# A change to a kernel

A Trainium2 kernel in raw Bass. Each change is traced through the code before it is run; then its result is given, and at the end why.

## The inputs

From the reference program:

~~~python
kernel_name = 'mk_xattn_ffn_d1_seqx_r2_1772a6'
~~~

The reference program's inputs, by name, type and shape:

~~~text
x: float32 [4, 2048, 512]
ctx_1024: float32 [4, 154, 512]
L0_xattn_Wq: float32 [1024, 512]
L0_xattn_Wk: float32 [512, 512]
L0_xattn_Wv: float32 [256, 512]
L0_xattn_Wo: float32 [512, 512]
L0_xattn_lam: float32 []
L0_xattn_g: float32 [512]
L0_ffn_ln1_g: float32 [512]
L0_ffn_ln1_b: float32 [512]
L0_ffn_w1: float32 [2048, 512]
L0_ffn_b1: float32 [2048]
L0_ffn_ln2_g: float32 [2048]
L0_ffn_ln2_b: float32 [2048]
L0_ffn_w2: float32 [512, 2048]
L0_ffn_b2: float32 [512]
~~~

## The kernel

This version passes the check below. Parts that the changes do not touch are left out, as marked.

~~~python
import math
from contextlib import ExitStack
import concourse.bass as bass
from concourse import mybir
F32 = mybir.dt.float32
F16 = mybir.dt.float16
ALU = mybir.AluOpType
ACT = mybir.ActivationFunctionType
AX = mybir.AxisListType
P = 128
D = 512
KD = D // P
BATCH, T, S = 4, 2048, 154
H, KV, DH = 16, 8, 32
HID = 2048
JH = HID // P
TB = 512
TT = TB // P
NBLK = BATCH * T // TB
BLK_PER_BATCH = T // TB
UNITS = 2 * H
KUNITS = 2 * KV
QM = UNITS * DH // P
UPT = P // DH
SR = S - P
SPAD = P + DH
STK = 3 * DH
STKM = STK + 3
# ... lines 29 to 32 left out
VC = DH + 1
EPS = 1e-5
LAMBDA_INIT = 0.8 - 0.6 * math.exp(-0.3 * 12)
UPB = 3
TBLK = -(-UNITS // UPB)
# ... lines 38 to 44 stand in the diff
LN1_ROWS_AT = {2: (0,), 3: (1,), 4: (2,), 5: (3,)}
X_HI_AT = {6: (0,), 7: (1,), 8: (2,), 9: (3,)}
X_LO_AT = {7: (0,), 8: (1,), 9: (2,), 10: (3,)}
def tokens(text):
    return [(w[0], int(w[1:])) for w in text.split()]
PE_PROLOGUE = tokens("x0 q0 q1 q2 a0 q3 m0 q4 m1 q5 t0 t1 m2 q6 t2 m3 q7 t3 m4 t4 t5 m5 t6 t7 m6 t8 t9 m7 t10 t11 m8 t12 t13 "
                     "m9 t14 t15 m10 n0")
DVE_PROLOGUE = tokens("x0 a0 t0 t1 t2 t3 m0 t4 t5 m1 t6 t7 m2 t8 m3 t9 t10 m4 t11 m5 t12 t13 m6 t14 t15 m7 m8 m9 m10 n0 n1")
ACT_PROLOGUE = tokens("x0 q0 q1 a0 q2 s0 q3 q4 q5 t0 t1 q6 t2 q7 t3 t4 t5 t6 t7 t8 t9 t10 t11 t12 t13 t14 t15")
POOL_PROLOGUE = tokens("q0 q1 p0 q2 q3 p1 q4 q5 p2 q6 q7 p3")
FIRST = tokens("r1 w0 s0 b0 w1 s1 x1 w2 v0 w3 s2 q0 w4 v1 w5 s3 w6 v2 w7 s4 q1 t0 w8 v3 w9 s5 q2 w10 v4 s6 t1 w11 v5 s7 q3 w12 v6 t2 "
               "w13 v7 w14 w15")
# ... lines 57 to 68 left out
def key_unit(slot):
    u = UPT * ORDER[slot // UPT] + slot % UPT
    return u // H * KV + (u % H) // (H // KV)
# ... lines 72 to 74 left out
def wait(eng, sem, c, per, k):
    if isinstance(c, int) and c * per + k <= 0:
        return
    eng.wait_ge(sem, c * per + k)
# ... lines 79 to 83 left out
def build(nc, x, ctx, wq, wk, wv, wo, lam, g, ln1_g, ln1_b, w1, b1, ln2_g, ln2_b, w2, b2, out):
    x_blk = x.rearrange("b t d -> (b t) d").rearrange("(c s p) d -> c p s d", s=TT, p=P)
    out_blk = out.rearrange("b t d -> (b t) d").rearrange("(c s p) d -> c p s d", s=TT, p=P)
    k_store = nc.dram_tensor("k_store", (STKM, KUNITS, BATCH, SPAD), F16, kind="Internal").ap()
    v_store = nc.dram_tensor("v_store", (BATCH, P, 2 * (KV * DH + QM // 2 * P)), F16, kind="Internal").ap()
    VM = KV * DH
    with ExitStack() as es:
        def sb(name, shape, dt):
            return es.enter_context(nc.sbuf_tensor(name, shape, dt))
        def sem(name):
            return es.enter_context(nc.semaphore(name))
        ps = es.enter_context(nc.psum_tensor("ps", [P, 8, 512], F32))
        B_SREST, B_Q, B_O, B_L = 4, 5, 6, 7
        def row_bank(c, tb):
            return (B_O, B_L, 0, 1)[tb % row_banks(c)]
# ... lines 99 to 105 stand in the diff
            if c == 1 and n == 0:
                return B_Q
            return (B_L, B_Q, B_Q, B_Q, B_L, 0, 1, 0)[n]
        B_H = 4
        wqT_hi, wqT_lo = sb("wqT_hi", [P, KD, 2 * H * DH], F16), sb("wqT_lo", [P, KD, 2 * H * DH], F16)
# ... lines 111 to 127 left out
        g2_row, out_const = sb("g2_row", [P, D], F32), sb("out_const", [P, D], F32)
        k_att = sb("k_att", [P, KUNITS, SPAD], F16)
# ... lines 130 to 136 left out
        stack = stack_raw[:].bitcast(F16).rearrange("p (u t) -> p u t", u=UNITS)
# ... lines 138 to 152 left out
        probs = probs_raw.rearrange("p (b n t) -> p b n t", b=2, n=5)
# ... lines 154 to 162 left out
        x_res = x_res_raw.rearrange("p (s d) -> p s d", s=TT)
# ... lines 164 to 178 left out
        p_split = [p16[:], attn_raw[:, 3 * TB:8 * TB].bitcast(F16).rearrange("p (e n t) -> p e n t", e=2, n=5)]
# ... lines 180 to 212 left out
        scale_g, shift_g = sb("scale_g", [P, TT], F32), sb("shift_g", [P, TT], F32)
        s_ident0, s_ident, s_consts = sem("ident_zero"), sem("ident_ready"), sem("consts_ready")
        s_vec, s_vect, s_vecc = sem("vectors_loaded"), sem("vectors_transposed"), sem("vectors_copied")
        s_w = [sem(f"ffn_weights_loaded{n}") for n in range(W_PIECES)]
        s_stage = [sem(f"stage_loaded{n}") for n in range(NSTG)]
        s_tile, s_tile_hi, s_tile_out = sem("tile_transposed"), sem("tile_hi"), sem("tile_out")
        s_gcol = sem("g_scaled")
        s_kv, s_k_hi, s_k_lo = sem("kv_product"), sem("k_hi"), sem("k_lo")
        s_kst, s_vst = sem("k_stored"), [sem(f"v_stored{b}") for b in range(BATCH)]
        s_krst, s_vhi, s_vnew = sem("key_rows_stored"), sem("v_scaled_and_hi"), sem("v_new")
        s_vones, s_sones, s_sone_row = sem("v_ones"), sem("stack_ones"), sem("stack_ones_stored")
        s_krows, s_v0 = sem("key_rows"), sem("v_cleared")
        s_aabs = sem("abs_summed_by_scalar")
        s_abs, s_abssum, s_scale = sem("abs_summed"), sem("abs_total"), sem("scale_step")
        s_round, s_sign, s_ternT, s_ternC = (sem(n) for n in (
            "weights_rounded", "sign_ready", "ternary_transposed", "ternary_copied"))
        s_w2 = sem("w2_transposed")
        s_b1ln, s_l2, s_pick, s_lnrow, s_lncopy, s_spread, s_bias, s_rows = (sem(n) for n in (
            "b1ln_split", "ln2_split", "pick_ready", "ln2_product", "ln2_copied", "ln2_spread", "bias_ready", "rows_ready"))
        s_xin, s_xres, s_katt, s_vatt = (sem(n) for n in (
            "x_in_loaded", "x_res_loaded", "k_att_loaded", "v_att_loaded"))
        s_st1, s_ag1, s_var1, s_rstd1, s_xhat1 = (sem(n) for n in (
            "ln1_stats", "ln1_aggr", "ln1_var", "ln1_rstd", "ln1_rows"))
        s_off1 = sem("ln1_offsets")
        s_xt, s_xt_hi, s_xt_lo = sem("x_transposed"), sem("x_hi"), sem("x_lo")
        s_xr_hi, s_xr32, s_xr_lo, s_xd = sem("x_rows_hi"), sem("x_rows_f32"), sem("x_rows_lo"), sem("x_rows_transposed")
        s_q, s_q_hi, s_q_lo = sem("q_product"), sem("q_hi"), sem("q_lo")
        s_pair_seen = sem("q_pair_seen")
        s_qst = [sem("even_pair_stacked"), sem("odd_pair_stacked")]
# ... lines 242 to 249 stand in the diff
        s_ast, s_aag, s_amq = sem("attn_stats"), sem("attn_aggr"), sem("attn_mean_square")
        s_var2, s_rstd2, s_rsc = sem("rms_var"), sem("rms_rstd"), sem("rms_scaled")
        s_wo, s_mid, s_st2, s_ag2, s_var3, s_rstd3, s_xhat2 = (sem(n) for n in (
            "out_projected", "mid_ready", "ln2_stats", "ln2_aggr", "ln2_var", "ln2_rstd", "ln2_rows"))
        s_ht, s_ht_hi, s_ht_lo = sem("h_transposed"), sem("h_hi"), sem("h_lo")
        s_f1, s_gelu, s_gsq, s_gg_hi, s_gg_lo, s_acc = (sem(n) for n in (
            "hidden", "gelu", "gelu_square", "gelu_hi", "gelu_lo", "gelu_summed"))
        s_f2, s_sums, s_gln, s_rstd4, s_const = (sem(n) for n in (
            "ffn_out", "gelu_sums", "gelu_ln_step", "gelu_rstd", "const_added"))
        s_stored = [sem(f"out_stored{tt}") for tt in range(TT)]
        s_gstep, s_gscaled = sem("gelu_ln_small_step"), sem("gelu_ln_scaled")
# ... lines 261 to 266 left out
        KGRP = [(m, pair) for m in range(KUNITS * DH // P) for pair in range(BATCH // 2)]
# ... lines 268 to 328 left out
        def _(sp):
# ... lines 330 to 351 left out
            def load_keys(b):
                if b:
                    wait(sp, s_s, b * BLK_PER_BATCH, 2 * QM, 0)
                sp.dma_start(k_att[0:STKM], k_store[:, :, b, :]).then_inc(s_katt, 16)
            def load_values(b):
                if b:
                    wait(sp, s_pv, b * BLK_PER_BATCH, QM, 0)
                hi, lo, rest_hi, rest_lo = (v_store[b][:, n0:n1] for n0, n1 in (
                    (0, VM), (VM, 2 * VM), (2 * VM, 2 * VM + MR * DH), (2 * VM + MR * DH, 2 * VM + 2 * MR * DH)))
                sp.dma_start(v_main[:, :, 0:DH], hi.rearrange("p (h d) -> p h d", d=DH)).then_inc(s_vatt, 16)
                sp.dma_start(v_main_lo, lo.rearrange("p (h d) -> p h d", d=DH)).then_inc(s_vatt, 16)
                sp.dma_start(v_rest.rearrange("p m i c -> p (m i) c")[:, :, 0:DH],
                             rest_hi.rearrange("p (h d) -> p h d", d=DH)).then_inc(s_vatt, 16)
                sp.dma_start(v_rest_lo.rearrange("p m i d -> p (m i d)"), rest_lo).then_inc(s_vatt, 16)
            def load_x_in(c):
                if c <= 2:
                    wait(sp, s_xt, c, TT, 0)
# ... lines 369 to 376 stand in the diff
                sp.dma_start_transpose(ternary_out(n)[0], sign_tile(n)).then_inc(s_w2, 16)
            def load_x_res(c, tt):
                if c:
                    wait(sp, s_stored[tt], c, 16, 0)
                sp.dma_start(x_res[:, tt, :], x_blk[c][:, tt, :]).then_inc(s_xres, 16)
            def stack_queries(c, p, before):
                wait(sp, s_q_lo, c, QM, 2 * p + 2)
                if before is not None:
                    sp.sem_inc(s_pair_seen, 1)
                    wait(sp, s_s, before, 2 * QM, 4 * p + 4)
                for i in range(UPT if c else UPT // 2):
                    slots = stack[:, PAIR * p:PAIR * (p + 1), :].rearrange("p (n i) t -> p n i t", n=2)
                    for c3, e in enumerate((0, 1, 0)):
                        sp.dma_start(slots[DH * c3:DH * c3 + DH, :, i, :],
                                     q_pair[p % 2][DH * i:DH * i + DH, :, e, :]).then_inc(s_qst[p % 2], 16)
# ... lines 392 to 397 left out
            def transpose_attn(c, mp):
                wait(sp, s_att_lo, c, KD, mp + 1)
                if c == 0 and mp == 0:
                    sp.wait_ge(s_xt, 2 * TT)
                sp.dma_start_transpose(attn16[:, mp, :, :].rearrange("p e (a t) -> p (e a) t", a=TT),
                                       attn_nat.rearrange("p e t -> p (e t)")).then_inc(s_attT, 16)
            def stack_maxima(c):
                wait(sp, s_nmc, c, 1, 1)
                for e in range(2):
                    sp.dma_start(stack[STK + e:STK + e + 1, :, :],
                                 negmaxT[UNITS * e:UNITS * (e + 1), :]).then_inc(s_nmst, 16)
            def store(c, tt):
                wait(sp, s_out, c, TT, tt + 1)
                sp.dma_start(out_blk[c][:, tt, :], x_res[:, tt, :]).then_inc(s_stored[tt], 16)
            def iteration(i):
                if i:
                    store(i - 1, 0)
                    for tt in range(1, TT):
                        store(i - 1, tt)
                        load_x_res(i, tt - 1)
                    load_x_res(i, TT - 1)
                if i == 0:
                    for p, (n0, n1) in enumerate(((0, 9), (9, 12))):
                        for n in range(n0, n1):
                            transpose_ternary(JH + n)
                        transpose_attn(0, p)
                        stack_queries(1, p, 0)
                    transpose_ternary(JH + 12)
                elif i + 1 < NBLK:
                    for p in range(QATT // 2):
                        transpose_attn(i, p)
                if i + 1 < NBLK and (i + 1) % BLK_PER_BATCH == 0:
                    load_keys((i + 1) // BLK_PER_BATCH)
                if i + 1 < NBLK:
                    transpose_attn(i, KD - 2)
                if i + 2 < NBLK:
                    load_x_in(i + 2)
                if i == 0:
                    for n in range(13, JH):
                        transpose_ternary(JH + n)
                if i + 1 < NBLK:
                    transpose_attn(i, KD - 1)
                if i + 1 < NBLK and (i + 1) % BLK_PER_BATCH == 0:
                    load_values((i + 1) // BLK_PER_BATCH)
                if i + 1 < NBLK:
                    for p in range(0 if i else QATT // 2, QM // 2):
                        stack_queries(i + 1, p, i)
                    if i + 2 < NBLK:
                        transpose_rows(i + 2)
                    stack_maxima(i + 1)
                else:
                    for mp in range(KD):
                        transpose_attn(i, mp)
            setup()
            for p in range(QM // 2):
                stack_queries(0, p, None)
                if p == 1:
                    sp.wait_ge(s_sones, 1)
                    sp.dma_start(stack[STKM - 1:STKM, :, :], stack_ones).then_inc(s_sone_row, 16)
# ... lines 457 to 459 left out
            for tt in range(TT):
                load_x_res(0, tt)
            stack_maxima(0)
            for i in range(NBLK):
                iteration(i)
            for tt in range(TT):
                store(NBLK - 1, tt)
            for tt in range(TT):
                sp.wait_ge(s_stored[tt], NBLK * 16)
        @block.gpsimd
        def _(pool):
            def store_keys(m):
                pool.wait_ge(s_k_lo, 2 * m + 2)
                for c3, e in enumerate((0, 0, 1)):
# ... lines 474 to 476 left out
            def setup():
# ... lines 478 to 484 left out
                for b in range(BATCH):
                    pool.dma_start(k_store[STK:STKM, :, b, :], kshift).then_inc(s_krst, 16)
                for m in range(KUNITS // UPT):
                    store_keys(m)
            def stack_queries(p):
                wait(pool, s_q_lo, 0, QM, 2 * p + 2)
                slots = stack[:, PAIR * p:PAIR * (p + 1), :].rearrange("p (n i) t -> p n i t", n=2)
                for i in range(UPT // 2, UPT):
                    for c3, e in enumerate((0, 1, 0)):
                        pool.dma_start(slots[DH * c3:DH * c3 + DH, :, i, :],
                                       q_pair[p % 2][DH * i:DH * i + DH, :, e, :]).then_inc(s_qst0[p % 2], 16)
# ... lines 496 to 501 left out
            def power_half(c, n):
                cols = slice(n * TT // 2, (n + 1) * TT // 2)
                wait(pool, s_var3, c, 2, n + 1)
                pool.tensor_tensor(rstd[:, 2, cols], var[:, 2, cols], neghalf[:, cols], ALU.pow).then_inc(s_rstd3, 1)
            def q_lo(c, n):
                wait(pool, s_q_hi, c, QM, n + 1)
# ... lines 508 to 524 stand in the diff
                    wait(pool, s_sums, c, 1, 0)
                    wait(pool, s_pv, c, QM, QM)
                    for e, src in ((0, gelu_t), (1, gsq_t)):
                        ins = pool.tensor_tensor(acc[:, e, :], src[:, 0, :], src[:, 1, :], ALU.add)
                else:
                    wait(pool, s_acc, c, JH - 1, j - 1)
                    for e, src in ((0, gelu_t), (1, gsq_t)):
                        ins = pool.tensor_tensor(acc[:, e, :], acc[:, e, :], src[:, j % NG, :], ALU.add)
                ins.then_inc(s_acc, 1)
            def iteration(i):
                ahead, ahead2 = i < NBLK - 1, i < NBLK - 2
                for what, n in ATTEND if i else FIRST:
                    if what == "r":
                        power(0, s_var1, s_rstd1, n)
# ... lines 539 to 546 stand in the diff
                power_half(i, 0)
                if ahead:
                    q_lo(i + 1, QATT)
# ... lines 550 to 553 left out
                if ahead:
                    for n in range(QATT + 1, QM):
# ... lines 556 to 566 left out
                elif what == "p":
                    stack_queries(n)
            for i in range(NBLK):
# ... lines 570 to 575 stand in the diff
                act.wait_ge(s_consts, 1)
                for n, (_, rows, kind, at) in enumerate(tiles):
                    act.wait_ge(s_tile, n + 1)
                    bank = ps[:, n % 4, :].rearrange("p (k r) -> p k r", k=KD)
                    if kind == "ctx":
                        b, r = at
                        act.copy(ctxT[:, :, b, r:r + rows], bank[:, :, 0:rows]).then_inc(s_tile_hi, 1)
                    elif kind in ("wk", "wv"):
                        dst = wkT if kind == "wk" else wvT
                        act.copy(dst[:, :, at * P:(at + 1) * P], bank).then_inc(s_tile_hi, 1)
# ... lines 586 to 593 left out
                    for g in keys_beside(n):
# ... lines 595 to 599 left out
                        act.copy(k16[:, m, 0, 2 * pair:2 * pair + 2, 0:S], src).then_inc(s_k_hi, 1)
# ... lines 601 to 623 left out
            def x_hi(c, tts=range(TT)):
                for tt in tts:
                    wait(act, s_xt, c, TT, tt + 1)
                    act.copy(xrows16[:, 0, :, tt * P:(tt + 1) * P],
                             ps[:, x_bank(c, tt), :].rearrange("p (k t) -> p k t", k=KD)).then_inc(s_xt_hi, 1)
            def q_hi(c, n):
# ... lines 630 to 635 left out
                act.mul(q32[:, n % 2, :], ps[:, query_bank(c, n), :], 1.0 / WSCALE).then_inc(s_q32, 1)
                wait(act, s_q32, c, QM, n + 1)
                act.copy(q_pair[p % 2][:, n % 2, 0, :], q32[:, n % 2, :]).then_inc(s_q_hi, 1)
            def exponentials(c, gi):
                buf, split = gi % 2, p_split[gi % 2]
                wait(act, s_s, c, 2 * QM, 2 * gi + 1)
                if gi == 0 and 0 < c < NBLK - 1:
                    wait_rows(act, s_xt, s_xd, c + 1)
                if gi >= 2:
# ... lines 645 to 655 stand in the diff
                act.copy(attn_nat[:, 0, :], attn.rearrange("p t d -> p (t d)")).then_inc(s_att_hi, 1)
            def h_hi(c):
                wait(act, s_ht, c, 1, 1)
# ... lines 659 to 661 left out
            def gelu(c, j):
# ... lines 663 to 665 left out
                if j >= NG:
                    wait(act, s_acc, c, JH - 1, max(1, j - NG))
                    wait(act, s_gg_lo, c, JH, j - NG + 1)
                act.activation(gelu_t[:, j % NG, :], ps[:, B_H + j % 2, :], ACT.Gelu, bias=bias1[:, j:j + 1],
                               scale=wstep[:, 0:1]).then_inc(s_gelu, 1)
                wait(act, s_gelu, c, JH, j + 1)
# ... lines 672 to 687 left out
            def ternary_copy(n):
# ... lines 689 to 692 left out
                act.copy(dst, src).then_inc(s_ternC, 1)
# ... lines 694 to 698 left out
            def x_rows_hi(c, tts):
                for tt in tts:
                    wait(act, s_xr32, c - 2, TT, tt + 1)
                    act.copy(x_split(tt)[:, 0, :], x_in[:, tt, :]).then_inc(s_xr_hi, 1)
            def load_table(function):
                act.activation(table[:, 1:2], table[:, 0:1], function)
            def iteration(i):
                ahead, ahead2 = i < NBLK - 1, i < NBLK - 2
# ... lines 707 to 749 left out
        def _(dve):
            def vector_columns():
# ... lines 752 to 756 left out
                dve.tensor_scalar(neglam[:], neglam[:], -1.0, None, ALU.mult).then_inc(s_gcol, 1)
            def setup():
# ... lines 759 to 771 left out
                dve.memset(v_main[:, :, DH], 1.0).then_inc(s_vones, 1)
                for i in range(UPT):
                    dve.memset(v_rest[DH * i:DH * i + SR, :, i, DH], 1.0).then_inc(s_vones, 1)
                dve.wait_ge(s_krows, 2)
                dve.memset(kshift[:, :, S:SPAD], 0.0).then_inc(s_krows, 1)
                dve.wait_ge(s_ident, 2)
                dve.tensor_copy(ident16[:], ident[:]).then_inc(s_consts, 1)
                for n, (_, rows, kind, at) in enumerate(tiles):
# ... lines 780 to 782 left out
                    if kind == "wq":
                        dve.wait_ge(s_tile_hi, n + 1)
                        cols = slice(at * P, (at + 1) * P)
                        dve.scalar_tensor_tensor(wqT_lo[:, :, cols], bank, WSCALE, wqT_hi[:, :, cols],
                                                 ALU.mult, ALU.subtract).then_inc(s_tile_out, 1)
# ... lines 788 to 794 left out
                    for g in keys_beside(n):
# ... lines 796 to 798 left out
                        dve.tensor_tensor(k16[:, m, 1, 2 * pair:2 * pair + 2, 0:S], src,
                                          k16[:, m, 0, 2 * pair:2 * pair + 2, 0:S], ALU.subtract).then_inc(s_k_lo, 1)
# ... lines 801 to 804 left out
                    for b in values_beside(n):
# ... lines 806 to 810 left out
                        dve.scalar_tensor_tensor(lo, src, VSCALE, hi, ALU.mult, ALU.subtract).then_inc(s_vnew, 1)
                        for i in range(UPT):
                            src, hi, lo = rest_values(b, i)
                            dve.scalar_tensor_tensor(lo, src, VSCALE, hi, ALU.mult, ALU.subtract).then_inc(s_vnew, 1)
            def weight_sum(n):
# ... lines 816 to 818 left out
                dve.tensor_reduce(wabs[:, w, col:col + 1], src, AX.X, ALU.add, apply_absolute_value=True).then_inc(s_abs, 1)
            def weight_scales():
# ... lines 821 to 827 left out
                dve.tensor_tensor(b1ln16[:, :, 1], b1ln_col, b1ln16[:, :, 0], ALU.subtract).then_inc(s_b1ln, 1)
# ... lines 829 to 833 left out
                dve.tensor_reduce(wtotal[:], ps[:, 4, 0:2 * (len(W1_CUTS) - 1)].rearrange("p (w c) -> p w c", w=2), AX.X,
                                  ALU.add).then_inc(s_scale, 1)
                dve.wait_ge(s_scale, 1)
                dve.tensor_scalar(wmean[:], wtotal[:], 1.0 / (HID * D), EPS, ALU.mult, ALU.max).then_inc(s_scale, 1)
# ... lines 838 to 842 left out
            def ternary(n):
                src, w = natural(n)
                dve.tensor_scalar(src, src, wscale[:, w:w + 1], ROUNDER, ALU.mult, ALU.add).then_inc(s_round, 1)
            def bias_vector():
# ... lines 847 to 850 left out
                dve.tensor_tensor(bias_sums[:, 1, 0:JH], parts[:, :, 0], parts[:, :, 1], ALU.add).then_inc(s_bias, 1)
                dve.wait_ge(s_bias, 3)
                dve.scalar_tensor_tensor(bias1, bias_sums[:, 1, 0:JH], wstep[:, 0:1], bias1, ALU.mult,
                                         ALU.add).then_inc(s_bias, 1)
            def output_vectors(j):
                if j == VECTORS_AT[0]:
# ... lines 857 to 860 left out
                    dve.tensor_scalar(pick[:, 1, :], pick[:, 0, :], -1.0, 1.0, ALU.mult, ALU.add).then_inc(s_pick, 1)
# ... lines 862 to 864 left out
                elif j == VECTORS_AT[4]:
                    dve.wait_ge(s_spread, 1)
                    dve.tensor_copy(g2_row[:], ps[:, 0, :]).then_inc(s_rows, 1)
                    dve.scalar_tensor_tensor(out_const[:], ps[:, 1, :], wstep[:, 1:2], out_const[:], ALU.mult,
                                             ALU.add).then_inc(s_rows, 1)
            def ln1_stats(c, tts=range(TT)):
# ... lines 871 to 882 left out
                dve.tensor_scalar(var[:, 0, :], mv[:, 0, :, 1], EPS, None, ALU.add).then_inc(s_var1, 1)
            def ln1_offsets(c):
                wait(dve, s_rstd1, c, 1, 1)
                dve.scalar_tensor_tensor(offset1[:], mv[:, 0, :, 0], -1.0, rstd[:, 0, :], ALU.mult,
                                         ALU.mult).then_inc(s_off1, 1)
            def ln1_rows(c):
                wait(dve, s_rstd1, c, 1, 1)
                for tt in range(TT):
                    rows = (x_in if c >= 2 else x_in0)[:, tt, :]
                    dve.tensor_scalar(rows, rows, mv[:, 0, tt, 0:1], rstd[:, 0, tt:tt + 1],
                                      ALU.subtract, ALU.mult).then_inc(s_xhat1, 1)
            def x_lo(c, tts=range(TT)):
                for tt in tts:
                    wait(dve, s_xt_hi, c, TT, tt + 1)
                    cols = slice(tt * P, (tt + 1) * P)
                    dve.tensor_tensor(xrows16[:, 1, :, cols], ps[:, x_bank(c, tt), :].rearrange("p (k t) -> p k t", k=KD),
                                      xrows16[:, 0, :, cols], ALU.subtract).then_inc(s_xt_lo, 1)
            def x_rows_lo(c, tts):
                for tt in tts:
                    wait(dve, s_xr_hi, c - 2, TT, tt + 1)
                    dve.tensor_tensor(x_split(tt)[:, 1, :], x_in[:, tt, :], x_split(tt)[:, 0, :],
                                      ALU.subtract).then_inc(s_xr_lo, 1)
# ... lines 905 to 911 left out
            def split_maxima(c):
# ... lines 913 to 915 left out
                dve.tensor_scalar(negmax16[:, :, 0, :], negmax, 1.0 / MSCALE, None, ALU.mult).then_inc(s_nmhi, 1)
                wait(dve, s_nmhi, c, 1, 1)
                dve.scalar_tensor_tensor(negmax16[:, :, 1, :], negmax, 1.0 / MSCALE, negmax16[:, :, 0, :],
                                         ALU.mult, ALU.subtract).then_inc(s_nmlo, 1)
            def copy_maxima(c):
                wait(dve, s_nmt, c, 1, 1)
                wait(dve, s_nmst, c, 32, 0)
# ... lines 923 to 934 stand in the diff
                wait(dve, s_pv, c, QM, gi + 1)
                dve.reciprocal(l_inv[:, odd, :, :], sums[:, :, :, DH]).then_inc(s_inv, 1)
                wait(dve, s_inv, c, QM, gi + 1)
                wait(dve, s_att, c, KD, mp)
                if odd:
                    wait(dve, s_att_hi, c, KD, mp)
                dve.tensor_tensor(o_norm[odd].rearrange("p (b u d) -> p b u d", b=2, d=DH), sums[:, :, :, 0:DH],
                                  l_inv[:, odd, :, :].unsqueeze(3).broadcast_to([P, 2, 2 * UPT, DH]),
                                  ALU.mult).then_inc(s_norm, 1)
                if odd:
                    wait(dve, s_norm, c, QM, gi + 1)
                    dve.scalar_tensor_tensor(o_norm[1], o_norm[1], neglam[:, 0:1], o_norm[0],
                                             ALU.mult, ALU.add).then_inc(s_att, 1)
                    wait(dve, s_att, c, KD, mp + 1)
                    for tt in range(TT):
                        ins = dve.bn_stats(attn_stats[:, tt, mp, :], attn[:, tt, :])
                    ins.then_inc(s_ast, 1)
            def attn_lo(c, mp):
                wait(dve, s_att_hi, c, KD, mp + 1)
                dve.tensor_tensor(attn_nat[:, 1, :], attn.rearrange("p t d -> p (t d)"), attn_nat[:, 0, :],
                                  ALU.subtract).then_inc(s_att_lo, 1)
            def rms_variance(c):
# ... lines 957 to 962 left out
                dve.tensor_tensor(attn_meansq, attn_mv[:, :, 0], attn_mv[:, :, 0], ALU.mult).then_inc(s_amq, 1)
                wait(dve, s_amq, c, 1, 1)
                dve.scalar_tensor_tensor(var[:, 1, :], attn_meansq, EPS * VSCALE * VSCALE, attn_mv[:, :, 1], ALU.add,
                                         ALU.add).then_inc(s_var2, 1)
            def mid_rows(c, ahead2):
# ... lines 968 to 972 left out
                dve.tensor_scalar(rms_scale[:], rstd[:, 1, :], (1.0 - LAMBDA_INIT) / WSCALE, None,
                                  ALU.mult).then_inc(s_rsc, 1)
                wait(dve, s_rsc, c, 1, 1)
                wait(dve, s_xres, c, 16 * TT, 16 * TT)
                def mid(half):
                    for tt in (2 * half, 2 * half + 1):
                        wait(dve, s_wo, c, TT, tt + 1)
                        dve.scalar_tensor_tensor(x_res[:, tt, :], ps[:, tt, :], rms_scale[:, tt:tt + 1],
                                                 x_res[:, tt, :], ALU.mult, ALU.add).then_inc(s_mid, 1)
                def variances(half):
                    tts = slice(2 * half, 2 * half + 2)
                    for tt in (2 * half, 2 * half + 1):
                        wait(dve, s_mid, c, TT, tt + 1)
                        dve.bn_stats(stats[:, 1, tt, :], x_res[:, tt, :]).then_inc(s_st2, 1)
                    wait(dve, s_st2, c, TT, 2 * half + 2)
# ... lines 988 to 991 left out
                    wait(dve, s_ag2, c, 2, half + 1)
                    dve.tensor_scalar(var[:, 2, tts], mv[:, 1, tts, 1], 1.0 + EPS, EPS * EPS, ALU.mult,
                                      ALU.add).then_inc(s_var3, 1)
# ... lines 995 to 998 left out
                for tt in range(TT):
                    wait(dve, s_rstd3, c, 2, tt // 2 + 1)
                    dve.tensor_scalar(xhat[:, tt, :], x_res[:, tt, :], mv[:, 1, tt, 0:1], rstd[:, 2, tt:tt + 1],
                                      ALU.subtract, ALU.mult).then_inc(s_xhat2, 1)
            def h_lo(c):
                for k in range(KD):
                    wait(dve, s_ht_hi, c, KD, k + 1)
                    dve.scalar_tensor_tensor(rows16[:, 1, k, :], ps[:, B_H + k, :], g1_col[:, k:k + 1],
                                             rows16[:, 0, k, :], ALU.mult, ALU.subtract).then_inc(s_ht_lo, 1)
            def gelu_lo(c, j):
                wait(dve, s_gg_hi, c, JH, j + 1)
                dve.scalar_tensor_tensor(gg16[:, j, 1, :], gelu_t[:, j % NG, :], g2_col[:, j:j + 1],
                                         gg16[:, j, 0, :], ALU.mult, ALU.subtract).then_inc(s_gg_lo, 1)
            def gelu_norm(c):
                G = 4
                wait(dve, s_sums, c, 1, 1)
                dve.tensor_scalar(mean_g[:], ps[:, B_H, 0:TT], 1.0 / HID, None, ALU.mult).then_inc(s_gstep, 1)
                wait(dve, s_gstep, c, G, 1)
                dve.tensor_tensor(meansq_g[:], mean_g[:], mean_g[:], ALU.mult).then_inc(s_gstep, 1)
                wait(dve, s_gstep, c, G, 2)
                dve.scalar_tensor_tensor(var_g[:], ps[:, B_H, TT:2 * TT], 1.0 / HID, meansq_g[:], ALU.mult,
                                         ALU.subtract).then_inc(s_gstep, 1)
                wait(dve, s_gstep, c, G, 3)
                dve.tensor_scalar(var[:, 3, :], var_g[:], EPS, None, ALU.add).then_inc(s_gln, 1)
                wait(dve, s_rstd4, c, 1, 1)
                dve.tensor_scalar(scale_g[:], rstd[:, 3, :], wstep[:, 1:2], None, ALU.mult).then_inc(s_gstep, 1)
                wait(dve, s_gstep, c, G, 4)
                dve.scalar_tensor_tensor(shift_g[:], mean_g[:], -1.0, scale_g[:], ALU.mult, ALU.mult).then_inc(s_gscaled, 1)
            def add_ffn(c, tt, bank):
                wait(dve, s_f2, c, TT, tt + 1)
                wait(dve, s_const, c, TT, tt + 1)
                if tt == 0:
# ... lines 1031 to 1043 stand in the diff
                    for n in range(ROUNDED_AHEAD):
                        ternary(JH + n)
                for what, n in ATTEND if i else FIRST:
                    if what == "s":
                        probs_lo(i, n)
# ... lines 1049 to 1059 left out
                    elif what == "x":
                        x_lo(n)
                    elif what == "g" and i:
# ... lines 1063 to 1070 stand in the diff
                h_lo(i)
                if ahead2:
                    ln1_offsets(i + 2)
                for j in range(JH):
                    beside = maxima_beside(j) if ahead else []
# ... lines 1076 to 1084 left out
                    if ahead and j == TLAST:
                        split_maxima(i + 1)
                if ahead:
# ... lines 1088 to 1102 left out
                    copy_maxima(0) if n else split_maxima(0)
            for i in range(NBLK):
                iteration(i)
# ... lines 1106 to 1112 stand in the diff
                pe.wait_ge(s_ident, 2)
                for n, (_, rows, kind, at) in enumerate(tiles):
                    pe.wait_ge(s_stage[n % NSTG], 16 * (n // NSTG + 1))
# ... lines 1116 to 1172 left out
            def bias_vector():
                pe.wait_ge(s_ternC, JH)
                wait(pe, s_q32, 0, QM, QM)
# ... lines 1176 to 1181 left out
            def output_vectors(j):
                if j == VECTORS_AT[1]:
                    pe.wait_ge(s_l2, 2)
                    wait(pe, s_q32, 1, QM, QM)
# ... lines 1186 to 1207 left out
            def queries(c, n):
                m = ORDER[n]
                wait_rows(pe, s_xt_lo, s_xd, c)
# ... lines 1211 to 1216 stand in the diff
                    else:
                        wait(pe, s_q32, c, QM, n)
                elif 2 <= n < 4:
                    wait(pe, s_q32, c, QM, n)
                elif n == 4:
                    wait(pe, s_norm, c - 1, QM, QM)
                elif 5 <= n < 7:
                    wait(pe, s_mid, c - 1, TT, n - 4)
                elif n == 7:
                    wait(pe, s_q32, c, QM, 6)
                for k in range(KD):
                    cols = slice(m * P, (m + 1) * P)
# ... lines 1229 to 1231 left out
            def row_scores(c, tb):
# ... lines 1233 to 1241 left out
                elif tb == 2:
                    wait(pe, s_q32, c, QM, QM)
                for w, u in enumerate(range(u0, u1)):
                    ins = pe.matmul(ps[:, row_bank(c, tb), w * S:(w + 1) * S], stack[0:STK, u, tt * P:(tt + 1) * P],
                                    k_att[0:STK, key_unit(u), 0:S], start=True, stop=True)
# ... lines 1247 to 1253 left out
            def scores(c, gi):
                if gi == 0:
                    wait(pe, s_nmst, c, 32, 32)
                    if c == 0:
# ... lines 1258 to 1283 stand in the diff
                    if c == 0:
                        wait(pe, s_xt_lo, 1, TT, TT)
                    elif c < NBLK - 1:
                        wait(pe, s_q32, c + 1, QM, 1)
                for tt in range(TT):
                    cols = slice(tt * P, (tt + 1) * P)
                    o = ps[:, B_O + tt // 2, tt % 2 * UPT * VC:(tt % 2 + 1) * UPT * VC].rearrange("p (i c) -> p i c", c=VC)
                    pe.matmul(o, split[:, 0, 4, cols], v_rest[:, mp, :, :], start=(tt % 2 == 0), stop=False)
                    pe.matmul(o, split[:, 1, 4, cols], v_rest[:, mp, :, :], start=False, stop=False)
                    pe.matmul(o[:, :, 0:DH], split[:, 0, 4, cols], v_rest_lo[:, mp, :, :], start=False, stop=False)
                    for i in range(UPT):
                        kv = (UPT * mp + i) // (H // KV)
                        pe.matmul(o[:, i, :], split[:, 0, i, cols], v_main[:, kv, :], start=False, stop=False)
                        pe.matmul(o[:, i, :], split[:, 1, i, cols], v_main[:, kv, :], start=False, stop=False)
                        ins = pe.matmul(o[:, i, 0:DH], split[:, 0, i, cols], v_main_lo[:, kv, :], start=False,
                                        stop=(tt % 2 == 1 and i == UPT - 1))
                ins.then_inc(s_pv, 1)
# ... lines 1301 to 1308 left out
            def h_transposes(c):
                if c == 0:
                    pe.wait_ge(s_w2, 16 * JH)
                if c < NBLK - 1:
                    wait(pe, s_q32, c + 1, QM, 5)
                else:
                    wait(pe, s_y, c - 1, TT, TT)
# ... lines 1316 to 1320 left out
            def hidden(c, j):
                if j >= 2:
                    wait(pe, s_gelu, c, JH, j - 1)
# ... lines 1324 to 1327 left out
                        ins = pe.matmul(ps[:, B_H + j % 2, :], w1T[:, k, j * P:(j + 1) * P], rows16[:, e, k, :],
                                        start=(k == 0 and e == 0), stop=(k == KD - 1 and e == 1))
                ins.then_inc(s_f1, 1)
# ... lines 1331 to 1339 stand in the diff
                if js[-1] == JH - 1:
                    ins.then_inc(s_f2, 1)
            def ffn_step(c, j, banks):
                wait(pe, s_gg_lo, c, JH, j + 1)
                for tt, bank in enumerate(banks):
# ... lines 1345 to 1349 left out
            def gelu_sums(c):
                wait(pe, s_acc, c, JH - 1, JH - 1)
                wait(pe, s_gelu, c, JH, JH - 1)
# ... lines 1353 to 1357 left out
            def iteration(i):
                ahead, ahead2 = i < NBLK - 1, i < NBLK - 2
                for what, n in ATTEND if i else FIRST:
                    if what == "s":
                        scores(i, n)
                    elif what == "b":
                        bias_vector()
                    elif what == "x":
                        pe.wait_ge(s_bias, 2)
# ... lines 1367 to 1381 stand in the diff
                        queries(i + 1, n)
                for tt in range(TT):
                    out_projection(i, tt, (0, 1, 2))
                for tt in range(TT):
                    out_projection(i, tt, (3,))
                if ahead:
                    for n in range(QATT, QEARLY):
                        queries(i + 1, n)
                h_transposes(i)
# ... lines 1391 to 1397 stand in the diff
                    if i == 0:
                        output_vectors(j)
                    for tb in beside[:2]:
                        row_scores(i + 1, tb)
                    if j >= FLAG:
                        ffn_step(i, j - FLAG, banks)
                    for tb in beside[2:]:
                        row_scores(i + 1, tb)
                for j in range(JH - FLAG, JH):
                    ffn_step(i, j, banks)
# ... lines 1408 to 1446 left out
~~~

## The check

Each version is built for the chip and then run in the instruction-level simulator with its race detector on. The run must end, and the outputs must be finite and agree with the reference within bounds. A version can fail by a data race, a semaphore race, a deadlock, NaN or inf, wrong values, a read of memory that it has not written, or a refusal by the build. The simulator fills memory that was never written with NaN and refuses most reads of bytes that still belong to an earlier tile.

## Change 1, to the kernel above

~~~diff
--- before.py
+++ after.py
@@ -38,7 +38,10 @@
 NT = TT * TBLK
 ORDER = [m for p in range(QM // 2) for m in (p, p + QM // 2)]
 ATTEND = [(w[0], int(w[1:] or 0)) for w in (
-    "e2 g f2 y0 y1 y2 s0 q0 z0 z1 z2 s1 h3 v0 s2 i3 v1 y3 z3 s3 q1 v2 s4 q2 t0 v3 s5 q3 v4 s6 t1 v5 s7 v6 t2 v7").split()]
+    "e1 c g e2 s0 e3 y0 y1 q0 s1 h1 v0 z0 z1 s2 h2 v1 y2 s3 q1 t0 z2 v2 s4 h3 v3 s5 h4 t1 y3 v4 s6 q2 z3 v5 s7 t2 q3 v6 v7").split()]
+LATE1 = 0
+LATE = {("e", 1): (1, LATE1, 10), ("e", 2): (1, 10, 14), ("e", 3): (1, 14, JH),
+        ("h", 1): (2, 0, 8), ("h", 2): (2, 8, JH), ("h", 3): (3, 0, 8), ("h", 4): (3, 8, JH)}
 QATT, QEARLY = 4, 7
 FLAG = 3
 NG = 3
@@ -99,7 +102,9 @@
         def row_banks(c):
             return 2 if c < 2 else 4
         def ffn_bank(tt):
-            return 2 + tt if tt < 2 else B_Q
+            return (2, 3, B_Q, B_Q)[tt]
+        def upper_banks(c, gi):
+            return slice(2, 5) if gi or c == 0 else slice(5, 8)
         def query_bank(c, n):
             if c == 0:
                 return TT - 1 if n % 2 else B_Q
@@ -242,8 +247,8 @@
         s_qst0 = [sem("even_pair_stacked_by_pool"), sem("odd_pair_stacked_by_pool")]
         s_t, s_tmax, s_nmhi, s_nmlo, s_nmt, s_nmc, s_nmst = (sem(n) for n in (
             "row_scores", "row_max", "negmax_hi", "negmax_lo", "negmax_transposed", "negmax_copied", "negmax_stacked"))
-        s_s, s_p, s_p_hi, s_r_hi, s_lo_dve, s_lo_pool, s_pv, s_inv, s_norm, s_att = (sem(n) for n in (
-            "scores", "probs", "probs_hi", "rest_probs_hi", "probs_lo_by_dve", "probs_lo_by_pool", "values_done", "inverse_sum",
+        s_s, s_p, s_p_hi, s_p_lo, s_pv, s_inv, s_norm, s_att = (sem(n) for n in (
+            "scores", "probs", "probs_hi", "probs_lo", "values_done", "inverse_sum",
             "values_normed", "attn_ready"))
         s_q32, s_y, s_out = sem("q_copied"), sem("ffn_out_read"), sem("out_ready")
         s_attT, s_att_hi, s_att_lo = sem("attn_transposed_by_dma"), sem("attn_hi"), sem("attn_lo")
@@ -369,8 +374,7 @@
                 else:
                     wait(sp, s_xr_lo, c - 2, TT, 0)
                 if c >= 2:
-                    wait(sp, s_lo_dve, c - 2, QM, QM - 1)
-                    wait(sp, s_lo_pool, c - 2, QM, QM - 1)
+                    wait(sp, s_p_lo, c - 2, QM, QM - 1)
                 sp.dma_start(x_in if c >= 2 else x_in0, x_blk[c]).then_inc(s_xin, 16)
             def transpose_ternary(n):
                 sp.wait_ge(s_sign, n + 1)
@@ -508,17 +512,19 @@
                 pair = q_pair[n // 2 % 2]
                 pool.tensor_tensor(pair[:, n % 2, 1, :], q32[:, n % 2, :], pair[:, n % 2, 0, :],
                                    ALU.subtract).then_inc(s_q_lo, 1)
-            def probs_lo(c, gi):
-                wait(pool, s_p_hi, c, 2 * QM, 2 * gi + 1)
-                split = p_split[gi % 2]
-                pool.tensor_tensor(split[:, 1, 0:2, :], probs[:, gi % 2, 0:2, :], split[:, 0, 0:2, :],
-                                   ALU.subtract).then_inc(s_lo_pool, 1)
             def add_constant(c, tts):
                 wait(pool, s_xhat2, c, TT, TT)
                 if c == 0:
                     pool.wait_ge(s_rows, 2)
                 for tt in tts:
                     pool.tensor_tensor(x_res[:, tt, :], x_res[:, tt, :], out_const[:], ALU.add).then_inc(s_const, 1)
+            def add_shift(c, tt):
+                wait(pool, s_gscaled, c, 1, 1)
+                wait(pool, s_y, c, TT, tt + 1)
+                if c == 0:
+                    pool.wait_ge(s_rows, 2)
+                pool.scalar_tensor_tensor(x_res[:, tt, :], g2_row[:], shift_g[:, tt:tt + 1], x_res[:, tt, :],
+                                          ALU.mult, ALU.add).then_inc(s_out, 1)
             def sum_gelu(c, j):
                 wait(pool, s_gsq, c, JH, j + 1)
                 if j == 1:
@@ -539,8 +545,8 @@
                     elif what == "g" and i:
                         add_constant(i - 1, range(TT))
                         power(3, s_gln, s_rstd4, i - 1)
-                    elif what == "s":
-                        probs_lo(i, n)
+                    elif what == "z" and i:
+                        add_shift(i - 1, n)
                     elif what == "q" and ahead:
                         q_lo(i + 1, n)
                 power(1, s_var2, s_rstd2, i)
@@ -570,6 +576,8 @@
                 iteration(i)
             add_constant(NBLK - 1, range(TT))
             power(3, s_gln, s_rstd4, NBLK - 1)
+            for tt in range(TT):
+                add_shift(NBLK - 1, tt)
         @block.scalar
         def _(act):
             def setup():
@@ -645,11 +653,10 @@
                     wait(act, s_pv, c, QM, gi - 1)
                 act.activation(probs[:, buf, 0:2, :], ps[:, 0:2, :], ACT.Exp).then_inc(s_p, 1)
                 wait(act, s_s, c, 2 * QM, 2 * gi + 2)
-                act.activation(probs[:, buf, 2:5, :], ps[:, 2:5, :], ACT.Exp).then_inc(s_p, 1)
-                for half in range(2):
+                act.activation(probs[:, buf, 2:5, :], ps[:, upper_banks(c, gi), :], ACT.Exp).then_inc(s_p, 1)
+                for half, slices in enumerate((slice(0, 2), slice(2, 5))):
                     wait(act, s_p, c, 2 * QM, 2 * gi + half + 1)
-                    act.copy(split[:, 0, 2 * half:2 * half + 2, :],
-                             probs[:, buf, 2 * half:2 * half + 2, :]).then_inc(s_p_hi, 1)
+                    act.copy(split[:, 0, slices, :], probs[:, buf, slices, :]).then_inc(s_p_hi, 1)
             def attn_hi(c, mp):
                 wait(act, s_att, c, KD, mp + 1)
                 wait(act, s_attT, c, 16 * KD, 16 * mp)
@@ -923,12 +930,11 @@
                 dve.tensor_copy(negmaxT, ps[0:2 * UNITS, B_O, 0:TB // 2].bitcast(F16)).then_inc(s_nmc, 1)
             def probs_lo(c, gi):
                 buf, split = gi % 2, p_split[gi % 2]
-                wait(dve, s_p, c, 2 * QM, 2 * gi + 2)
-                dve.tensor_copy(split[:, 0, 4, :], probs[:, buf, 4, :]).then_inc(s_r_hi, 1)
-                wait(dve, s_p_hi, c, 2 * QM, 2 * gi + 2)
-                wait(dve, s_r_hi, c, QM, gi + 1)
-                dve.tensor_tensor(split[:, 1, 2:5, :], probs[:, buf, 2:5, :], split[:, 0, 2:5, :],
-                                  ALU.subtract).then_inc(s_lo_dve, 1)
+                for half, slices in enumerate((slice(0, 2), slice(2, 5))):
+                    wait(dve, s_p_hi, c, 2 * QM, 2 * gi + half + 1)
+                    ins = dve.tensor_tensor(split[:, 1, slices, :], probs[:, buf, slices, :], split[:, 0, slices, :],
+                                            ALU.subtract)
+                ins.then_inc(s_p_lo, 1)
             def normalise(c, gi):
                 mp, odd = divmod(gi, 2)
                 sums = ps[:, B_O:B_L + 1, 0:2 * UPT * VC].rearrange("p b (u c) -> p b u c", c=VC)
@@ -1031,13 +1037,6 @@
                     wait(dve, s_gstep, c, 4, 4)
                 dve.scalar_tensor_tensor(x_res[:, tt, :], ps[:, bank, :], scale_g[:, tt:tt + 1], x_res[:, tt, :],
                                          ALU.mult, ALU.add).then_inc(s_y, 1)
-            def add_shift(c, tt):
-                wait(dve, s_gscaled, c, 1, 1)
-                wait(dve, s_y, c, TT, tt + 1)
-                if c == 0:
-                    dve.wait_ge(s_rows, 1)
-                dve.scalar_tensor_tensor(x_res[:, tt, :], g2_row[:], shift_g[:, tt:tt + 1], x_res[:, tt, :],
-                                         ALU.mult, ALU.add).then_inc(s_out, 1)
             def iteration(i):
                 ahead, ahead2 = i < NBLK - 1, i < NBLK - 2
                 if i == 0:
@@ -1063,8 +1062,6 @@
                         gelu_norm(i - 1)
                     elif what == "y" and i:
                         add_ffn(i - 1, n, ffn_bank(n))
-                    elif what == "z" and i:
-                        add_shift(i - 1, n)
                 mid_rows(i, ahead2)
                 if ahead2:
                     ln1_stats(i + 2, (2, 3))
@@ -1106,7 +1103,6 @@
             gelu_norm(NBLK - 1)
             for tt in range(TT):
                 add_ffn(NBLK - 1, tt, tt)
-                add_shift(NBLK - 1, tt)
         @block.tensor
         def _(pe):
             def setup():
@@ -1211,6 +1207,8 @@
                 if c == 0:
                     if n >= 2:
                         wait(pe, s_q32, c, QM, n - 1)
+                elif n == 0 and c >= 2:
+                    wait(pe, s_p, c - 1, 2 * QM, 2)
                 elif n == 1:
                     if c >= 2:
                         wait(pe, s_y, c - 2, TT, TT)
@@ -1258,26 +1256,29 @@
                         pe.wait_ge(s_ternC, JH)
                         pe.wait_ge(s_sone_row, 16)
                     if c:
-                        wait(pe, s_gln, c - 1, 1, 1)
-                        wait(pe, s_y, c - 1, TT, 2)
+                        wait(pe, s_gelu, c - 1, JH, JH)
                     if 0 < c < NBLK - 1:
                         wait_rows(pe, s_xt_lo, s_xd, c + 1)
+                elif gi == 1 and c:
+                    wait(pe, s_p, c, 2 * QM, 1)
+                    wait(pe, s_gln, c - 1, 1, 1)
+                    wait(pe, s_y, c - 1, TT, 2)
                 else:
                     wait(pe, s_p, c, 2 * QM, 2 * gi)
+                upper = upper_banks(c, gi).start
                 for i in range(UPT):
                     u = UPT * gi + i
-                    ins = pe.matmul(ps[:, i, :], k_att[0:STKM, key_unit(u), 0:P], stack[0:STKM, u, :], start=True, stop=True)
+                    ins = pe.matmul(ps[:, i if i < 2 else upper + i - 2, :], k_att[0:STKM, key_unit(u), 0:P], stack[0:STKM, u, :], start=True, stop=True)
                     if i == 1:
                         ins.then_inc(s_s, 1)
                 for i in range(UPT):
                     u = UPT * gi + i
-                    ins = pe.matmul(ps[DH * i:DH * i + DH, B_SREST, :], k_att[0:STKM, key_unit(u), P:SPAD],
+                    ins = pe.matmul(ps[DH * i:DH * i + DH, upper + 2, :], k_att[0:STKM, key_unit(u), P:SPAD],
                                     stack[0:STKM, u, :], start=True, stop=True)
                 ins.then_inc(s_s, 1)
             def values(c, gi):
                 mp, split = ORDER[gi] % (QM // 2), p_split[gi % 2]
-                wait(pe, s_lo_dve, c, QM, gi + 1)
-                wait(pe, s_lo_pool, c, QM, gi + 1)
+                wait(pe, s_p_lo, c, QM, gi + 1)
                 wait(pe, s_norm, c, QM, gi)
                 if gi == 0:
                     pe.wait_ge(s_vatt, 64 * (c // BLK_PER_BATCH + 1))
@@ -1331,9 +1332,11 @@
             def ffn_late(c, tt, js):
                 for j in js:
                     if j == 0 and tt == 2:
-                        wait(pe, s_gelu, c, JH, JH)
-                    elif j == 0:
+                        wait(pe, s_p, c + 1, 2 * QM, 2)
+                    elif j == 0 and tt > 2:
                         wait(pe, s_y, c, TT, tt)
+                    elif tt == 1:
+                        wait(pe, s_gg_lo, c, JH, j + 1)
                     for e in range(2):
                         ins = pe.matmul(ps[:, ffn_bank(tt), :], gg16[:, j, e, tt * P:(tt + 1) * P], w2T[:, j, :],
                                         start=(j == 0 and e == 0), stop=(j == JH - 1 and e == 1))
@@ -1367,15 +1370,11 @@
                         x_transposes(n)
                     elif what == "v":
                         values(i, n)
-                    elif what == "e" and i:
-                        ffn_late(i - 1, n, range(JH // 4))
+                    elif (what, n) in LATE and i:
+                        tt, j0, j1 = LATE[what, n]
+                        ffn_late(i - 1, tt, range(j0, j1))
+                    elif what == "c" and i:
                         transpose_maxima(i)
-                    elif what == "f" and i:
-                        ffn_late(i - 1, n, range(JH // 4, JH))
-                    elif what == "h" and i:
-                        ffn_late(i - 1, n, range(JH // 2))
-                    elif what == "i" and i:
-                        ffn_late(i - 1, n, range(JH // 2, JH))
                     elif what == "g" and i:
                         gelu_sums(i - 1)
                     elif what == "q" and ahead:
@@ -1391,7 +1390,7 @@
                 if ahead:
                     for n in range(QEARLY, QM):
                         queries(i + 1, n)
-                banks = (2, 3) if ahead else range(TT)
+                banks = (2,) if ahead else range(TT)
                 for j in range(JH):
                     beside = maxima_beside(j) if ahead else []
                     hidden(i, j)
~~~

### Trace

1. Hunks in order.
 - `ATTEND` gets a new token order, and `LATE` maps e1–e3 and h1–h4 to (tt, j0, j1).
 - `ffn_bank` is now (2, 3, 5, 5). `upper_banks` gives banks 5–7 for gi 0 of c > 0, and 2–4 otherwise.
 - `s_r_hi`, `s_lo_dve` and `s_lo_pool` become one semaphore, `s_p_lo`; `load_x_in` waits on it.
 - Pool loses `probs_lo` and gains `add_shift` (a `scalar_tensor_tensor` on x_res, g2_row and shift_g), plus a tail loop.
 - ACT `exponentials` reads the new upper banks and copies split slices 0:2 and 2:5.
 - DVE `probs_lo` does both halves; `add_shift` leaves DVE.
 - PE `queries` gets a new n == 0 wait. `scores` gets new waits at gi 0 and gi 1 and the new banks. `values` waits on `s_p_lo`.
 - PE `ffn_late` has new waits, the token dispatch is new, and `banks` becomes `(2,)`.

2. Scores, gi 0, with i = 1. Banks 0, 1 and 5–7 are written. Is bank 5 still holding hidden outputs of block 0 (`B_H + j % 2` is 4 or 5)? `wait(pe, s_gelu, c - 1, JH, JH)` asks for 16 at c = 1, so every gelu read has finished. Bank 6 takes the transposed maxima from token c. `wait(pe, s_nmst, c, 32, 32)` follows `copy_maxima` and `stack_maxima`, so that read is over. Bank 4 (gelu sums) is not touched by gi 0. This closes.

3. Scores, gi 1, with c = 1. Banks 0–4 are written. `wait(pe, s_p, c, 2 * QM, 1)` asks for 17, which covers the lower exponentials of gi 0 in banks 0–1. `s_gln` ≥ 1 comes after `var_g` was read from bank 4. `s_y` ≥ 2 comes after add_ffn read banks 2 and 3. The order on PE is e1, g, e2, s0, e3, s1, so the producers of y0 and y1 (block 0's ffn_step tt 0, and e3) precede s1 and can finish. This closes.

4. Query 0 at i = 1. It is `queries(2, 0)`, whose bank is B_L = 7, just used by s0. The new `wait(pe, s_p, c - 1, 2 * QM, 2)` asks for 16 + 2 = 18, which is the upper exponential of gi 0. s0 was issued earlier on PE, so this can be met. `values(1, 0)` then waits `s_q32` for block 2 before writing bank 7. This closes.

5. h1 at i = 1. It is `ffn_late(0, 2, range(0, 8))` in bank 5. `wait(pe, s_p, c + 1, 2 * QM, 2)` with c = 0 asks for 18, so bank 5's exponential has been read. This closes. h2 finishes tt 2 and increments `s_f2`; y2 on DVE can follow.

6. Query 1 at i = 1. Tokens around it: "s2 h2 v1 y2 s3 q1 t0 z2 v2 s4 h3 v3 s5 h4 t1 y3". The call is `queries(2, 1)`, because `ahead` holds and the branch is `queries(i + 1, n)`. In it:
 `elif n == 1:` / `if c >= 2:` / `wait(pe, s_y, c - 2, TT, TT)`.
 With c = 2 this waits for `s_y` ≥ 0·4 + 4 = 4. Which increments can have arrived? `s_y` is raised by 1 in `add_ffn`, so 4 requires `add_ffn(0, 3)`.

7. Can `add_ffn(0, 3)` finish while PE stands at q1? It begins with `wait(dve, s_f2, c, TT, tt + 1)`, that is `s_f2` ≥ 4. Block 0's increments are:
 - one for tt 0, from the ffn steps in bank 2 (`banks = (2,)`);
 - one for tt 1 at e3 (range 14–16);
 - one for tt 2 at h2 (range 8–16);
 - one for tt 3 at h4, `LATE["h", 4] = (3, 8, JH)`, where `js[-1] == JH - 1`.
 h3 and h4 stand after q1 in the same PE stream. So `s_f2` stays at 3, `s_y` stays at 3, and q1 wants 4. PE cannot go past its own wait, and the only producer of the missing increment is behind it on PE.

8. Could another path break the cycle? The old order had "h3 v0 s2 i3 v1 y3 z3 s3 q1", where tt 3 was finished before q1, so the full TT count was right there. The diff touches `queries` only by adding the n == 0 branch; the n == 1 lines are context and keep the count TT. The tail `add_ffn(NBLK - 1, ...)` is unreachable at this point. i = 0 uses `FIRST`, where q1 means c = 1 and takes the else branch, so the fault first bites at i = 1. No printed line raises `s_y` elsewhere. The cycle holds on every schedule.

9. Bank 5 after q1. Query 1 lands in bank 5, and h3 then starts tt 3 there with only `wait(pe, s_y, c, TT, tt)`, asking for 3, and no wait on `s_q32`. Is ACT's read of query 1 ordered before it? s4 waits for gi 3's exponentials, which do not imply `q_hi(2, 1)` if ACT follows the token order s3 then q1 (its loop is left out). This is a possible race, but PE never reaches h3.

10. Pool `add_shift`. The operands x_res, g2_row and shift_g are all SBUF, so the GpSimd PSUM ban in the Trainium skill's PSUM page is respected. g2_row is written by the first `s_rows` increment, and `pool.wait_ge(s_rows, 2)` covers it; shift_g is covered by `s_gscaled`. Whether the builder takes `scalar_tensor_tensor` on this engine the Trainium skill does not say, which leaves a small chance of a refusal.

11. Probs. ACT copies slices 0:2 and 2:5 with one `s_p_hi` each. DVE waits 2·gi + 1 and 2·gi + 2 and then increments `s_p_lo` once, on its second subtract. The Trainium skill describes VectorE as a strict FIFO queue, and a held-over first subtract of similar length precedes the second. `values` then asks gi + 1, which matches one increment per gi. Slice 4's high part, formerly copied by DVE, is now in ACT's 2:5. Counts agree.

12. Weighing. The certain fault is in step 7: at i = 1 PE waits at q1 for all four y reads of block 0, while the fourth depends on h3 and h4 later in PE's own order. The bank 5 race of step 9 lies behind it. A build refusal over the Pool instruction is only possible. The forecast is that the run stops in a deadlock.

Verdict before the run: it deadlocks (chance of passing: 3 in 100).

### Result

The version was refused by the build.

~~~text
ValueError: I-1900: Engine Pool is invalid for TensorScalarPtr instruction. Must be DVE. A scalar_tensor_tensor runs only on the Vector engine (DVE), and the compiler refuses the program. Use nc.vector.scalar_tensor_tensor
  line 473, in build: @block.gpsimd
  line 576, in _: iteration(i)
  line 549, in iteration: add_shift(i - 1, n)
  line 526, in add_shift: pool.scalar_tensor_tensor(x_res[:, tt, :], g2_row[:], shift_g[:, tt:tt + 1], x_res[:, tt, :],
~~~

## Why change 1 failed

Another version passed the same check. Against the failing version (the hunks that bear on the fault; 3 others are left out):

~~~diff
--- before.py
+++ after.py
@@ -518,13 +514,6 @@
                     pool.wait_ge(s_rows, 2)
                 for tt in tts:
                     pool.tensor_tensor(x_res[:, tt, :], x_res[:, tt, :], out_const[:], ALU.add).then_inc(s_const, 1)
-            def add_shift(c, tt):
-                wait(pool, s_gscaled, c, 1, 1)
-                wait(pool, s_y, c, TT, tt + 1)
-                if c == 0:
-                    pool.wait_ge(s_rows, 2)
-                pool.scalar_tensor_tensor(x_res[:, tt, :], g2_row[:], shift_g[:, tt:tt + 1], x_res[:, tt, :],
-                                          ALU.mult, ALU.add).then_inc(s_out, 1)
             def sum_gelu(c, j):
                 wait(pool, s_gsq, c, JH, j + 1)
                 if j == 1:
@@ -545,8 +534,6 @@
                     elif what == "g" and i:
                         add_constant(i - 1, range(TT))
                         power(3, s_gln, s_rstd4, i - 1)
-                    elif what == "z" and i:
-                        add_shift(i - 1, n)
                     elif what == "q" and ahead:
                         q_lo(i + 1, n)
                 power(1, s_var2, s_rstd2, i)
@@ -576,8 +563,6 @@
                 iteration(i)
             add_constant(NBLK - 1, range(TT))
             power(3, s_gln, s_rstd4, NBLK - 1)
-            for tt in range(TT):
-                add_shift(NBLK - 1, tt)
         @block.scalar
         def _(act):
             def setup():
@@ -1037,6 +1022,13 @@
                     wait(dve, s_gstep, c, 4, 4)
                 dve.scalar_tensor_tensor(x_res[:, tt, :], ps[:, bank, :], scale_g[:, tt:tt + 1], x_res[:, tt, :],
                                          ALU.mult, ALU.add).then_inc(s_y, 1)
+            def add_shift(c, tt):
+                wait(dve, s_gscaled, c, 1, 1)
+                wait(dve, s_y, c, TT, tt + 1)
+                if c == 0:
+                    dve.wait_ge(s_rows, 1)
+                dve.scalar_tensor_tensor(x_res[:, tt, :], g2_row[:], shift_g[:, tt:tt + 1], x_res[:, tt, :],
+                                         ALU.mult, ALU.add).then_inc(s_out, 1)
             def iteration(i):
                 ahead, ahead2 = i < NBLK - 1, i < NBLK - 2
                 if i == 0:
@@ -1062,6 +1054,8 @@
                         gelu_norm(i - 1)
                     elif what == "y" and i:
                         add_ffn(i - 1, n, ffn_bank(n))
+                    elif what == "z" and i:
+                        add_shift(i - 1, n)
                 mid_rows(i, ahead2)
                 if ahead2:
                     ln1_stats(i + 2, (2, 3))
@@ -1103,6 +1097,7 @@
             gelu_norm(NBLK - 1)
             for tt in range(TT):
                 add_ffn(NBLK - 1, tt, tt)
+                add_shift(NBLK - 1, tt)
         @block.tensor
         def _(pe):
             def setup():
@@ -1211,11 +1206,13 @@
                     wait(pe, s_p, c - 1, 2 * QM, 2)
                 elif n == 1:
                     if c >= 2:
-                        wait(pe, s_y, c - 2, TT, TT)
+                        wait(pe, s_y, c - 2, TT, 3)
                     else:
                         wait(pe, s_q32, c, QM, n)
                 elif 2 <= n < 4:
                     wait(pe, s_q32, c, QM, n)
+                    if n == 2 and c >= 2:
+                        wait(pe, s_y, c - 2, TT, TT)
                 elif n == 4:
                     wait(pe, s_norm, c - 1, QM, QM)
                 elif 5 <= n < 7:
@@ -1333,8 +1330,10 @@
                 for j in js:
                     if j == 0 and tt == 2:
                         wait(pe, s_p, c + 1, 2 * QM, 2)
-                    elif j == 0 and tt > 2:
+                    elif j == 0 and tt == 3:
                         wait(pe, s_y, c, TT, tt)
+                        if c + 2 < NBLK:
+                            wait(pe, s_q32, c + 2, QM, 2)
                     elif tt == 1:
                         wait(pe, s_gg_lo, c, JH, j + 1)
                     for e in range(2):
~~~

The message names the pair: an instruction and its engine. Change 1 moved `add_shift` from `dve` to `pool`, so its body became `pool.scalar_tensor_tensor(x_res[:, tt, :], g2_row[:], shift_g[:, tt:tt + 1], x_res[:, tt, :], ...)`. That instruction is compiled as TensorScalarPtr, and the message states the deciding rule: it "runs only on the Vector engine (DVE)".

The build traces the gpsimd block with `iteration(i)`. At i = 0 the tokens come from `FIRST` and the branch `elif what == "z" and i:` cannot be taken. At i = 1 the first `z` token of `ATTEND` calls `add_shift(0, 0)`, and the call is refused. Memory and counts play no part: all three operands are SBUF tensors.

The repair deletes the Pool function, its `z` branch and its tail loop. It puts `add_shift` back on `dve`, with the same `s_gscaled`, `s_y` and `s_rows` waits that the passing kernel had there, plus the branch and the tail call. This cures the refusal, because the arithmetic now stands on the engine that has the instruction.

On a chip. The build refuses this version, so no program exists and nothing reaches a chip.

The trace in hindsight. Step 10 looked at the right instruction but tested only where its operands lie and whether they are ready, then left "a small chance of a refusal". Every printed `scalar_tensor_tensor` in the passing kernel is on `dve`, and the printed Pool compute calls are `tensor_tensor`. That pattern was the clue; the rule itself comes from the message.

Step 12 ranked a deadlock first, though a build refusal is met before any instruction runs.

The cycle in steps 6 to 8 is sound on the printed lines but was not run: `wait(pe, s_y, c - 2, TT, TT)` at q1 needs h4, which stands later on PE. The passing version lowers it to 3 and moves the full count to n == 2. The bank 5 gap of step 9 is also closed there, by `wait(pe, s_q32, c + 2, QM, 2)` before tt 3.

To carry over. When a change moves a compute call to another engine, check that this engine has that very instruction before tracing waits and counts; legal operand memory does not show it, and a build refusal comes before any deadlock.
